# A change to a kernel

A Trainium2 kernel in Tile. Each change is traced through the code before it is run; then its result is given, and at the end why.

## The inputs

From the reference program:

~~~python
kernel_name = 'mk_cond_resid_d1_seqx_r2_324d77'
_drawn_inputs = setup_inputs
def setup_inputs(seed: int=0):
    np.random.seed(seed)
    _w = jnp.asarray
    def _rec_inputs():
        import jax
        import jax.numpy as jnp
        _rk = jax.random.key(seed)
        x = 7.22e-05 + 1 * jax.random.normal(jax.random.fold_in(_rk, 1), (16, 512, 1024), jnp.float32)
        _lenS = 512 - jax.random.randint(jax.random.fold_in(_rk, 7), (16,), 0, max(1, 512 // 4) + 1, jnp.int32)
        _lenS2 = 512 - jax.random.randint(jax.random.fold_in(_rk, 8), (16,), 0, max(1, 512 // 4) + 1, jnp.int32)
        cond_2048 = jax.random.bernoulli(jax.random.fold_in(_rk, 11), 0.5063, (16, 1024)).astype(jnp.float32)
        return (x, cond_2048)
    x, cond_2048 = _rec_inputs()
    def _L0_cond_setup():
        import jax, jax.numpy as jnp
        import numpy as np
        NH = 8
        NEG = -1e+30
        key = jax.random.key(seed)
        k1, k2, k3, k4 = jax.random.split(key, 4)
        B, D, T = (4, 512, 1024)
        x = jax.random.normal(k1, (B, D, T), dtype=jnp.float32)
        mask = jax.random.randint(k2, (B, T), 0, 2).astype(jnp.float32)
        lim = float(np.sqrt(6.0 / (D + D)))
        Wq = jax.random.uniform(k3, (D, D), dtype=jnp.float32, minval=-lim, maxval=lim)
        Wo = jax.random.uniform(k4, (D, D), dtype=jnp.float32, minval=-lim, maxval=lim)
        return {'x': x, 'mask': mask, 'Wq': Wq, 'Wo': Wo}
    _L0_cond_all = _L0_cond_setup()
    _L0_cond_in = {k: v for k, v in _L0_cond_all.items() if k in ('Wq', 'Wo')}
    del _L0_cond_all
    return {'x': x, 'cond_2048': cond_2048, 'L0_cond_Wq': _L0_cond_in['Wq'], 'L0_cond_Wo': _L0_cond_in['Wo']}
def setup_inputs(seed=0):
    import zlib
    import numpy as np
    out = dict(_drawn_inputs(seed))
    spreads = {}
    factors = {}
    for name, (base, spread) in spreads.items():
        noise = np.random.default_rng([zlib.crc32(name.encode()), seed]).standard_normal(out[name].shape)
        drawn = base * np.exp(spread * noise) if base else spread * noise
        out[name] = jnp.asarray(drawn.astype(out[name].dtype))
    for name, factor in factors.items():
        out[name] = (out[name] * factor).astype(out[name].dtype)
    return out
~~~

## The kernel

This version passes the check below. Parts that the changes do not touch are left out, as marked.

~~~python
from contextlib import ExitStack, contextmanager
import numpy as np
import concourse.bacc as bacc
import concourse.bass as bass
import concourse.tile as tile
from concourse import mybir
from concourse.bass_utils import run_bass_kernel_spmd
from concourse.masks import make_identity
F32 = mybir.dt.float32
F32R = mybir.dt.float32r
F16 = mybir.dt.float16
I32 = mybir.dt.int32
AF = mybir.ActivationFunctionType
ALU = mybir.AluOpType
AX = mybir.AxisListType
PS = bass.MemoryType.PSUM
P = 128
D = 512
T = 1024
H = 8
DK = 64
NP = H // 2
DC = D // P
TB = T // P
SCALE = 0.125
NEG = -1.0e30
C = 544
CT = C - 512
CQ = C + 2
HG = H // 2
NB = TB + 1
NMIN = 384
MMAX = 60.0
MMIN = 2.0 ** -13
SX = 256.0
SW = 4096.0
XMAX = 32768.0
WMAX = 16384.0
HPO = 300
FIRST = {544: 40, 528: 54, 512: 0}
class Fast:
    def __init__(self, ctx, tc, x, x_nat, mask_t, wq_t, wo_t, out):
# ... lines 43 to 47 left out
        pool = lambda name, bufs, **k: ctx.enter_context(tc.tile_pool(name=name, bufs=bufs, **k))
        self.const = pool("const", 1)
        self.one = pool("one", 1)
# ... lines 51 to 53 left out
        self.ps_0 = self.begun.enter_context(tc.tile_pool(name="ps_0", bufs=2, space=PS))
        self.ps_w = self.begun.enter_context(tc.tile_pool(name="ps_w", bufs=1, space=PS))
        self.context_out, self.left, self.read = None, [], []
        self.main = lambda: pool("ps_s", 1, space=PS).tile([P, 6, 512], F32, tag="s", name="pss")
# ... lines 58 to 66 left out
    def sb(self, shape, dt, tag, bufs=1):
        return self.one.tile(shape, dt, tag=tag, bufs=bufs, name=tag)
    def pm(self, shape):
        return self.ps_m.tile(shape, F32, tag="m", name="pm")
    def setup(self, mask_t):
        nc, const = self.nc, self.const
        B = self.B
        fixed = self.fixed = lambda name, shape, dt=F32: const.tile(shape, dt, name=name)
# ... lines 75 to 82 left out
        def iota(name, shape, pattern, base=0, mult=0, dt=F32):
            t = fixed(name, shape, dt)
            nc.gpsimd.iota(t, pattern=pattern, base=base, channel_multiplier=mult,
                           allow_small_or_imprecise_dtypes=True)
            return t
# ... lines 88 to 102 left out
        for a in sorted(set(self.wide)):
            k = self.wide.index(a)
            nc.gpsimd.memset(self.cap[:, k:k + self.wide.count(a)], float(a))
        self.later16 = fixed("later16", [P, B - 2, TB], F16)
# ... lines 107 to 132 left out
    def load(self, name, c, half=None, after=None):
        if name not in self.w:
            self.w[name] = tuple(self.fixed("w" + name + k, [P, DC, D], F16) for k in "hl")
        cols = slice(0, D) if half is None else slice(half * D // 2, (half + 1) * D // 2)
        raw = self.sb([P, D], F32, "xa", 13)[:, cols]
        self.once(self.nc.sync.dma_start(out=raw, in_=self.src[name][c * P:(c + 1) * P, cols]), after)
        self.raw[name, c, half] = raw, cols
    def split(self, name, c, half=None):
        nc = self.nc
        raw, cols = self.raw[name, c, half]
        hi, lo = (w[:, c, cols] for w in self.w[name])
        nc.scalar.activation(hi, raw, AF.Copy, scale=SW)
        nc.vector.scalar_tensor_tensor(lo, raw, SW, hi, ALU.mult, ALU.subtract)
# ... lines 146 to 159 left out
        at = self.at16
# ... lines 161 to 167 left out
    def permute(self):
        nc, B = self.nc, self.B - 2
        at, mh = self.at16, self.later16
        each = self.sb([P, B, TB, B], F16, "ch", 2)
        nc.vector.tensor_tensor(each, at.unsqueeze(2).broadcast_to([P, B, TB, B]),
                                mh.rearrange("p b j -> p j b").unsqueeze(1).broadcast_to([P, B, TB, B]), ALU.mult)
        with nc.allow_low_precision(reason="one of the terms is 0 or 1, the others are 0"):
            nc.vector.tensor_reduce(self.later16, each, AX.X, ALU.add)
    def active(self, b0, b1):
        nc = self.nc
        if b0:
            mh = self.later16[:, b0 - 2:b1 - 2]
            self.act = mh, mh
            return
        B = b1 - b0
        mb = self.sb([P, B, TB], F32, "sc", 3)
        nc.vector.tensor_scalar(mb, self.mt[:, b0:b1], 0.5, None, ALU.is_gt)
        mh = self.sb([P, B, TB], F16, "mh")
        nc.vector.tensor_copy(mh, mb)
        self.act = mb, mh
    def slots(self, b0, b1):
        nc = self.nc
        B = b1 - b0
        NC = B * TB
# ... lines 192 to 205 left out
        slot = self.sb([P, NC], F32, "sc", 3)
# ... lines 207 to 226 left out
    def facts(self, b0, b1):
        self.facts_sums(b0, b1)
        self.facts_end(b0, b1)
    def facts_sums(self, b0, b1):
        nc = self.nc
        B = b1 - b0
# ... lines 233 to 249 left out
    def facts_end(self, b0, b1):
        nc = self.nc
        B = b1 - b0
        ok = self.ok[:, b0:b1]
        t = self.sb([P, B], F32, "sc", 3)
        pe = self.pm([P, B])
        nc.tensor.matmul(pe, lhsT=self.on16, rhs=self.whole_masks, start=True, stop=True)
        nc.vector.tensor_scalar(t, pe, float(T), None, ALU.is_equal)
        nc.vector.tensor_tensor(ok, ok, t, ALU.mult)
    def hot(self, b):
        nc = self.nc
        ol = self.st[b]["ol"] = self.sb([P, TB, P], F16, "tmp", 2)
        lo = self.lo[:, b]
        nc.vector.tensor_tensor(ol, self.io128.unsqueeze(1).broadcast_to([P, TB, P]),
                                lo.unsqueeze(2).broadcast_to([P, TB, P]), ALU.is_equal)
    def index(self, b):
# ... lines 266 to 273 left out
        i = s["at"] = nc.vector.tensor_scalar(s["idx"], pi, base, None, ALU.add).ins
        with self.behind(i):
# ... lines 276 to 281 left out
            A = s["A"] = self.wide[b]
# ... lines 283 to 287 left out
    def behind(self, *ins):
        with ExitStack() as st:
            for i in ins:
                st.enter_context(self.tc.issue_after(i))
            yield
    def once(self, dma, after):
        if after is not None:
            self.tc.add_manual_dep(dma.ins, after.name,
                                   mybir.DependencyInfo(mybir.DependencyClass.Sync, mybir.DependencyReason.DATA),
                                   reason="other transfers come first")
    def warm(self, n):
        t = self.ps_w.tile([P, P], F32, tag="av", name="warm")
        with self.behind(self.pe):
            for _ in range(n):
                self.nc.tensor.matmul(t, lhsT=self.on16, rhs=self.on16, start=True, stop=True)
    def needs(self, i, *others):
        for o in others:
            self.tc.add_manual_dep(i, o.name, mybir.DependencyInfo(mybir.DependencyClass.Sync, mybir.DependencyReason.DATA),
                                   reason="the same banks")
    def other_banks(self, i, *others):
        for o in others:
            self.tc.declare_no_dep(i, o, reason="other banks")
    def post(self, transfer, before=None, urgent=True):
        if self.paced:
            (self.urgent if urgent else self.spare).append([before, transfer])
        else:
            if before:
                before()
            transfer()
    def later(self, f):
        if self.paced:
            self.soon.append(f)
        else:
            f()
    def issue(self):
        line = self.urgent or self.spare
        if line:
            before, transfer = line.pop(0)
            if before:
                before()
            transfer()
        if self.spare and self.spare[0][0]:
            self.spare[0][0]()
            self.spare[0][0] = None
    def rows(self, idx, tile):
        n = idx.shape[0]
        with self.behind(*self.pool):
            dma = self.nc.gpsimd.indirect_dma_start(out=tile[:n], out_offset=None, in_=self.x,
                                                    in_offset=bass.IndirectOffsetOnAxis(ap=idx, axis=0))
        self.once(dma, self.beat)
        self.pool = [dma.ins]
        return tile
    def gather(self, b, j):
        self.post(lambda: self.gather_now(b, j))
    def gather_now(self, b, j):
        s = self.st[b]
        if j < 4:
            s["xa"].append(self.rows(s["idx"][:, j:j + 1], self.sb([P, D], F32, "xa", 13)))
        else:
            s["xt"] = self.rows(s["idx"][:s["A"] - 512, 4:5], self.sb([P, D], F32, "xt"))
    def start(self, b):
        s = self.st[b] = {"xa": [], "xx": [], "v": [], "c": [], "nm": [], "corr": [], "xm": []}
        s["ms2"] = self.sb([P, 2 * DC], F32, "ms2", 2)
    def load_half(self, b, k, after=None):
        c, h = k // 2, k % 2
        t = self.sb([P, T // 2], F32, *((("xm", 2), ("ub", 3), ("xi", 8), ("xi", 8))[k // 2 if b < 2 else 0]))
        self.once(self.nc.sync.dma_start(out=t, in_=self.x_nat[b, c * P:(c + 1) * P, h * T // 2:(h + 1) * T // 2]), after)
        self.st[b]["xm"].append(t)
    def sum_half(self, b, k):
        s = self.st[b]
        with self.behind(*self.exp):
            self.nc.scalar.activation(s["xm"][k], s["xm"][k], AF.Copy, accum_out=s["ms2"][:, k:k + 1])
    def load_all(self, b, c, after=None):
        if c == 0:
            self.st[b]["row"] = self.nc.values_load(self.first_row[0:1, b - 2:b - 1], engines=[mybir.EngineType.SP], min_val=0,
                                                    max_val=self.B - 1, skip_runtime_bounds_check_because="a rank's batch is one of all")
        t = self.sb([P, T], F32, "xm", 2)
        src = self.x_nat[bass.ds(self.st[b]["row"], 1), c * P:(c + 1) * P, :].rearrange("o p t -> (o p) t")
        self.once(self.nc.sync.dma_start(out=t, in_=src), after)
        self.st[b]["xm"].append(t)
    def xsplit(self, dst, src, scaled=False):
        nc = self.nc
        with self.tc.high_priority(offset=HPO):
            if scaled:
                nc.vector.tensor_copy(self.xh[dst], src)
                self.xs = nc.vector.tensor_tensor(self.xl[dst], src, self.xh[dst], ALU.subtract).ins
            else:
                nc.scalar.activation(self.xh[dst], src, AF.Copy, scale=SX)
                self.xs = nc.vector.scalar_tensor_tensor(self.xl[dst], src, SX, self.xh[dst], ALU.mult, ALU.subtract).ins
    def range_x(self, b, c):
        nc, s = self.nc, self.st[b]
        if c == 0:
            s["top4"] = self.sb([P, DC], F32, "top4", 2)
        nc.vector.tensor_reduce(s["top4"][:, c:c + 1], self.xh[:, c, :s["A"] + 1], AX.X, ALU.max, apply_absolute_value=True)
        if c == DC - 1:
            nc.vector.tensor_reduce(self.big[:, b:b + 1], s["top4"], AX.X, ALU.max)
    def range_w(self, name, c):
        k = self.B + DC * "qo".index(name) + c
        self.nc.vector.tensor_reduce(self.big[:, k:k + 1], self.w[name][0][:, c, :], AX.X, ALU.max, apply_absolute_value=True)
    def ranges(self):
        nc, B = self.nc, self.B
        ok = self.sb([P, B + 2 * DC], F16, "okr")
        nc.vector.tensor_scalar(ok[:, :B], self.big[:, :B], XMAX, None, ALU.is_le)
        nc.vector.tensor_scalar(ok[:, B:], self.big[:, B:], WMAX, None, ALU.is_le)
        pe = self.pm([P, B + 2 * DC])
        nc.tensor.matmul(pe, lhsT=self.on16, rhs=ok, start=True, stop=True)
        least = self.sb([P, 1], F32, "okl")
        nc.vector.tensor_reduce(least, pe, AX.X, ALU.min)
        nc.vector.tensor_scalar(least, least, float(P), None, ALU.is_equal)
        nc.vector.tensor_scalar(self.ok, self.ok, least, None, ALU.mult)
    def xt(self, b, k):
        nc, s = self.nc, self.st[b]
        A = s["A"]
        n = P if k < 4 else A - 512
        if n:
            x = s["xa"][k] if k < 4 else s["xt"]
            if b == 0:
                pt = self.ps_0.tile([P, 2, D], F32, tag="s", name="pss")[:, 0, :DC * n].rearrange("p (c n) -> p c n", c=DC)
# ... lines 406 to 423 left out
    def query(self, b, e, g):
# ... lines 425 to 427 left out
        A = s["A"]
# ... lines 429 to 437 left out
        with self.tc.high_priority(offset=HPO):
# ... lines 439 to 442 left out
    def qsplit(self, b, e):
        nc, s = self.nc, self.st[b]
        A = s["A"]
# ... lines 446 to 451 left out
        S = C if A > 512 else A
# ... lines 453 to 456 left out
        def spread():
            lo, up = slice(0, DK), slice(DK, P)
            nc.sync.dma_start(out=xx[lo, 0:2, :], in_=hl[lo, 0:2, :])
            nc.sync.dma_start(out=xx[up, 0:2, :], in_=hl[lo, 1:3, :])
            nc.sync.dma_start(out=xx[lo, 2:4, :], in_=hl[up, 0:2, :])
            self.last_xx = nc.sync.dma_start(out=xx[up, 2:4, :], in_=hl[up, 1:3, :]).ins
        self.later(spread)
        s["xx"].append(xx)
    def squares(self, v, dst, act=False, first=False):
        nc = self.nc
        sq = self.sb([P, H, DK], F32, "tmp", 2)[:, :v.shape[1]]
        if act:
            i = nc.scalar.activation(sq, v, AF.Square).ins
            if first:
                self.exp = [i]
        else:
            nc.vector.tensor_tensor(sq, v, v, ALU.mult)
        nc.vector.tensor_reduce(dst, sq, AX.X, ALU.add)
    def value(self, b, e):
        nc, s = self.nc, self.st[b]
        if e == 0:
            s["sd"] = self.sb([P, DC, H], F32, "sd")
        pv = self.pm([P, 4, P])
        for k in range(4):
            if b == 0:
                nc.tensor.transpose(pv[:, k, :], s["q"][:, e, k * P:(k + 1) * P], self.ident)
            else:
                for h in range(2):
                    nc.tensor.matmul(pv[:, k, h * DK:(h + 1) * DK], lhsT=s["xx"][e][:, 2 * h, k * P:(k + 1) * P],
                                     rhs=self.two, start=True, stop=True)
        v = self.sb([P, 4, P], F32, "v", 6)
        with self.tc.high_priority(offset=HPO):
            nc.scalar.copy(v, pv)
        s["v"].append(v)
        self.squares(v.rearrange("p k (h d) -> p (k h) d", h=2), s["sd"][:, e, :], e < 2 if b == 0 else e == 0, b == 0)
    def tail_copy(self, b, g):
        s = self.st[b]
        n = s["A"] - 512
        r = P // n
        self.nc.scalar.copy(self.qt.rearrange("p k r t -> p k (r t)").rearrange("p k (r t) -> p k r t", t=n),
                            s["q"][:, 2 * g:2 * g + 2, 512:512 + n].unsqueeze(2).broadcast_to([P, 2, r, n]))
# ... lines 498 to 519 left out
    def shift(self, b, g):
        self.peaks(b, g)
        self.top(b, g)
        self.bottom(b, g)
    def peaks(self, b, g):
        nc, s = self.nc, self.st[b]
        hs = slice(HG * g, HG * g + HG)
        sm = self.smcol[g][:, :HG]
        nc.vector.tensor_reduce(sm.rearrange("p (e h) -> p e h", h=2),
                                s["sd"][:, 2 * g:2 * g + 2, :].rearrange("p e (k h) -> p e h k", h=2), AX.X, ALU.max)
        if s["A"] > 512:
            nc.vector.tensor_tensor(sm, sm, s["sdt"][:, hs], ALU.max)
    def top(self, b, g):
        nc, s = self.nc, self.st[b]
        pt = self.pm([P, P])
        nc.tensor.transpose(pt, self.smcol[g], self.ident)
        m = s["m"] = self.sb([P, 1], F32, "m", 2)
        with self.tc.high_priority(offset=HPO):
            nc.vector.tensor_reduce(m, pt, AX.X, ALU.max)
# ... lines 539 to 542 left out
        s["at"] = nc.tensor.matmul(pb, lhsT=m.broadcast_to([P, P]), rhs=self.ident[:, :HG], start=True, stop=True).ins
        nm = self.sb([P, HG + 1], F32, "nm", 4)
        with self.tc.high_priority(offset=HPO):
# ... lines 546 to 560 left out
    def means(self, b):
        nc, s = self.nc, self.st[b]
        s["mq"] = self.sb([P, DC], F32, "mq", 3)
        nc.vector.tensor_scalar(s["mq"], s["q"][:, :, s["A"]], SX, None, ALU.mult)
    def tail_scores(self, b, p):
        nc, s = self.nc, self.st[b]
        A = s["A"]
        CH = A // 2
# ... lines 569 to 584 left out
            def spread():
                s["pt"] = self.sb([P, 2, C], F32R, "pt")[:, :, :A]
                half = slice(0, DK), slice(DK, P)
                for k in range(2):
                    nc.sync.dma_start(out=s["pt"][half[k], k, :].bitcast(F32), in_=hi[half[k]].bitcast(F32))
                    nc.sync.dma_start(out=s["pt"][half[1 - k], k, :].bitcast(F32), in_=lo[half[k]].bitcast(F32))
            self.later(spread)
    def scores(self, b, p, u):
        nc, s = self.nc, self.st[b]
        A = s["A"]
# ... lines 595 to 604 left out
        for j, (k, i, at) in enumerate(places):
# ... lines 606 to 640 left out
    def attend(self, b, p, after=None):
        nc, s = self.nc, self.st[b]
        A = s["A"]
        CH = A // 2
# ... lines 645 to 668 left out
    def recip(self, b, p):
        self.recip_sums(b, p)
        self.recip_rows(b, p)
# ... lines 672 to 687 left out
    def recip_rows(self, b, p):
# ... lines 689 to 692 left out
        with self.tc.high_priority(offset=HPO):
            nc.vector.tensor_copy(rr, pt[:10])
        rd = self.dram.tile([10, P], F32, tag="rd", name="rd")
        nc.sync.dma_start(out=rd, in_=rr)
        A = s["A"]
# ... lines 698 to 702 left out
    def norm(self, b, p):
# ... lines 704 to 719 left out
        A = s["A"]
# ... lines 721 to 732 left out
    def product(self, ch, cl, cols, po=None, es=range(DC)):
        nc = self.nc
        if po is None:
            po = self.pm([P, D])
        wh, wl = self.w["o"]
        for e in es:
            for k, (a, w) in enumerate(((ch, wh), (ch, wl), (cl, wh))):
                mm = nc.tensor.matmul(po[:cols.stop - cols.start], lhsT=a[:, e, cols], rhs=w[:, e, :],
                                      start=(e == 0 and k == 0), stop=(e == DC - 1 and k == 2))
                self.other_banks(mm.ins, *self.read)
        return po
    def plus(self, x, po):
        return self.nc.vector.scalar_tensor_tensor(x, po, 1.0 / (SX * SW), x, ALU.mult, ALU.add).ins
    def project(self, b, i, *part):
        s = self.st[b]
        po = self.product(s["ch"], s["cl"], slice(i * P, (i + 1) * P), *part)
        x = s["xa"][i]
        with self.tc.high_priority(offset=HPO):
            read = self.plus(x, po)
        if part and i:
            self.read.append(read)
        self.scatter(s["idx"][:, i:i + 1], x)
    def late(self, b, j, tag="xi", bufs=8):
        self.post(lambda: self.late_now(b, j, *(("xg", 1) if j == 4 else (tag, bufs))), urgent=j == 4)
    def late_now(self, b, j, tag, bufs):
        s = self.st[b]
        idx = s["tails"][:len(self.group[b]) * CT] if j == 4 else s["idx"][:P if j < 8 else T - self.kept[b] - 3 * P, j:j + 1]
        s.setdefault("xi", {})[j] = self.rows(idx, self.sb([P, D], F32, tag, bufs)), idx
# ... lines 761 to 765 left out
        po = self.product(*s["ct"], slice(0, m), *part)
        if m > n:
            us = self.sb([P, D], F32, "tmp", 2)
            nc.scalar.activation(us[n:m], po[n:m], AF.Copy, scale=1.0 / (SX * SW))
            self.spread(group, [us[k:k + 1, :] for k in range(n, m)])
        x, idx = s["xi"][4]
        self.plus(x[:n], po[:n])
        self.scatter(idx, x[:n])
    def project_means(self, b):
        nc = self.nc
        group = self.group[b]
        n = len(group)
        m = self.sb([P, 2, NP, n], F16, "um")
        for k, o in enumerate(group):
            mq = self.st[o]["mq"]
            nc.vector.tensor_copy(m[:, 0, :, k], mq)
            nc.vector.tensor_tensor(m[:, 1, :, k], mq, m[:, 0, :, k], ALU.subtract)
        po = self.product(m[:, 0], m[:, 1], slice(0, n))
        us = self.sb([P, D], F32, "tmp", 2)
        nc.scalar.activation(us[:n], po[:n], AF.Copy, scale=1.0 / (SX * SW))
        self.spread(group, [us[k:k + 1, :] for k in range(n)])
    def spread(self, group, rows):
        nc = self.nc
        ud = self.dram.tile([len(group), D], F32, tag="ud", name="ud")
        for k, row in enumerate(rows):
            nc.sync.dma_start(out=ud[k:k + 1, :], in_=row)
        for k, o in enumerate(group):
            ub = self.st[o]["ub"] = self.sb([P, D], F32, "ub", 3)
            nc.sync.dma_start(out=ub, in_=ud[k:k + 1, :].broadcast_to([P, D]))
    def rest(self, b, j):
        s = self.st[b]
        def add():
            x, idx = s["xi"][j]
            n = idx.shape[0]
            self.once(self.nc.vector.tensor_tensor(x[:n], x[:n], s["ub"][:n], ALU.add), self.beat)
        def leave():
            x, idx = s["xi"][j]
            self.scatter_now(idx, x[:idx.shape[0]])
        self.post(leave, add, False)
    def scatter(self, idx, x):
        self.post(lambda: self.scatter_now(idx, x))
    def scatter_now(self, idx, x):
        with self.behind(*(() if self.pool and self.pool[0] in self.scatters else self.pool)):
            dma = self.nc.gpsimd.indirect_dma_start(out=self.out, out_offset=bass.IndirectOffsetOnAxis(ap=idx, axis=0),
                                                    in_=x, in_offset=None)
        self.once(dma, self.beat)
        i = dma.ins
        self.tc.declare_no_dep(i, group="scatter", reason="the slots of all batches are different rows")
        self.tc.add_to_no_dep_group("scatter", i)
        self.scatters.append(i)
        self.pool = [i]
    def last(self, b):
        for f in self.soon:
            f()
        self.soon = []
        while self.urgent or self.spare:
            self.issue()
        self.paced = False
        s = self.st[b]
        pos = [self.pm([P, D])] + [self.ps[:, k, :] for k in range(3)]
        chunk = lambda i: slice(i * P, (i + 1) * P)
        self.recip_sums(b, 3)
        self.product(s["ch"], s["cl"], chunk(0), pos[0], range(3))
        self.recip_rows(b, 3)
        self.attend(b, 3)
        for i in range(1, 4):
            self.product(s["ch"], s["cl"], chunk(i), pos[i], range(3))
        self.norm(b, 3)
        self.read = []
        for i in range(4):
            self.project(b, i, pos[i], range(3, DC))
    def run(self, flag):
        B = self.B
        L = lambda f, *a: lambda: f(*a)
        S = [(p, i) for p in range(NP) for i in range(4)]
        S.insert(1, (0, None))
        S.insert(10, (1, None))
        N = len(S)
        def xt(n):
            return [(0.45, L(self.xt, n, c)) for c in range(4)] + [(0.25, L(self.xt, n, 4))]
        def query(n, e, g):
            u = [(1.37, L(self.query, n, e, g))]
            return u + [(0, L(self.qsplit, n, e))] if g else u
        def value(n, e):
            return [(0.45, L(self.value, n, e))]
        def project(o, *i):
            return [(2.6, L(self.project, o, k)) for k in i]
        self.group = {}
        ends = list(range(B - 3, -1, -3))[::-1] + [B - 1]
        tails, rests = {}, {}
        for i, e in enumerate(ends):
            g = list(range(ends[i - 1] + 1 if i else 0, e + 1))
            for k, b in enumerate(g):
                self.group[b] = g
                rests.setdefault(min(e + 1 + (k if e < B - 3 else k // 2), B - 1), []).append(b)
            tails[e + 1] = e
        for b in range(2):
            self.start(b)
        for c in range(DC):
            self.load("q", c, 0)
        self.active(0, 2)
        self.slots(0, 2)
        self.warm(36)
        self.hot(0)
        self.index(0)
        for j in range(5):
            self.gather(0, j)
        for k in range(2 * DC):
            self.load_half(0, k)
        for k in range(2 * DC):
            self.sum_half(0, k)
        with self.behind(self.st[0]["at"]):
            for c in range(DC):
                self.split("q", c, 0)
            with self.tc.high_priority(offset=HPO):
                self.order()
            self.setup2()
        self.warm(60)
        for k in range(3):
            self.xt(0, k)
            self.warm(8)
        for c in range(DC):
            self.load("q", c, 1, self.pe)
        def index1():
            with self.behind(self.last_xs):
                self.hot(1)
                self.index(1)
        g1 = [(0, L(self.gather, 1, j)) for j in range(5)]
        def rest1():
            with self.behind(self.last_xx):
                for k in range(DC, 2 * DC):
                    self.load_half(1, k)
        def shift0():
            with self.tc.high_priority(offset=HPO):
                self.shift(0, 0)
        first = query(0, 0, 0) + xt(0)[3:] + [(0, L(self.facts, 0, 2))] + query(0, 1, 0) + query(0, 0, 1)
        first += [(0, index1)] + value(0, 0) + g1[:1] + query(0, 1, 1)[:1] + g1[1:2]
        first += [(0, L(self.split, "q", c, 1)) for c in range(DC)]
        first += [(0, lambda k=k: self.load_half(1, k, self.last_xt)) for k in range(DC)] + [(0, rest1)]
        first += value(0, 1) + [(0, L(self.tail_copy, 0, 0)), (0, L(self.value_tail, 0, 0))] + query(0, 2, 0) + g1[2:3] + query(0, 2, 1)[:1] + g1[3:4]
        first += [(0, L(self.sum_half, 1, k)) for k in range(3)] + [(0, shift0)]
        for _, f in first:
            f()
        with self.behind(self.st[0]["top"]):
            for _, f in query(0, 1, 1)[1:] + query(0, 2, 1)[1:]:
                f()
        first_top = self.st[0]["top"]
        self.begun.close()
        self.ps = self.main()
        def apart(f, *a):
            def run():
                with self.behind(first_top):
                    f(*a)
            return run
        self.paced = True
        begin = g1[4:] + [(1.5, lambda: None)] + query(0, 3, 0) + value(0, 2) + query(0, 3, 1)
        begin += [(0, L(self.tail_copy, 0, 1)), (0, L(self.means, 0))] + xt(1)[:2] + value(0, 3)
        begin += [(0.25, L(self.value_tail, 0, 1))]
        begin += [(0, L(self.load, "o", c, None, first_top)) for c in range(DC)]
        begin += [(0, apart(self.range_x, 0, c)) for c in range(DC)] + [(0, apart(self.range_w, "q", c)) for c in range(DC)]
        groups = [(2, 4), (4, 8), (8, 11), (11, B - 2), (B - 2, B)]
        todo, carry = [], []
        if True:
            for b in range(B + 1):
                o, n = b - 1, b + 1
                if b == B:
                    self.last(o)
                    break
                free, sums, rows, third, tail, rest = {}, [], [], [], [], []
                if b:
                    sums, rows, third = [(0, L(self.recip_sums, o, 3))], [(0.1, L(self.recip_rows, o, 3))], [(0, L(self.norm, o, 3))]
                if n < B:
                    if b in tails:
                        free[0] = [L(self.late, o, 4)]
                        tail = [(2.6, L(self.project_tail, o))]
                    for x in rests.get(b, []):
                        free.setdefault(0, []).extend(L(self.late, x, j) for j in range(5, 9))
                        rest += [(0, L(self.rest, x, j)) for j in range(5, 9)]
                second = [(0, L(self.norm, o, 2))] if b else []
                P_ = (lambda *i: project(o, *i)) if b else (lambda *i: [])
                vt = lambda o, g: [(0.25, L(self.value_tail, o, g))] if self.wide[o] > 512 else []
                pk, tp, bt = ((lambda o, g, f=f, c=c: [(c, L(f, o, g))]) for f, c in ((self.peaks, 0), (self.top, 0.1), (self.bottom, 0.1)))
                new = [g for g in groups if b == g[0] - 2], [g for g in groups if b == g[0] - 1]
                if n < B:
                    q, x, v = (lambda e, g: query(n, e, g)), xt(n)[2 if b == 0 else 0:], (lambda e: [(0.25, L(self.value, n, e))])
                    tc, tv = ((lambda g, f=f, c=c: [(c, L(f, n, g))]) for f, c in ((self.tail_copy, 0), (self.value_tail, 0.25)))
                    rng = [(0, L(self.range_x, n, c)) for c in range(DC)]
                    ahead = b + 2 < B
                    hot, index = ([(c, L(f, b + 2))] if ahead else [] for f, c in ((self.hot, 0), (self.index, 0.2)))
                    take = [(0, L(self.gather, b + 2, j)) for j in range(5 if self.wide[b + 2] > 512 else 4)] if ahead else []
                    if self.wide[n] == 512:
                        tc = tv = lambda g: []
                    if b:
                        pre = [(0, L(self.active, *g)) for g in new[0]]
                        post = [(0.3, L(self.slots, *g)) for g in new[0]] + [(0, L(self.facts_sums, *g)) for g in new[1]]
                        end = [(0.1, L(self.facts_end, *g)) for g in new[1]]
                        plan = {(0, 0): sums + x[:2], (1, 1): carry, (2, 0): second + x[2:3], (2, 1): x[3:4] + vt(b, 1),
                                (3, 0): x[4:] + value(b, 3) + q(0, 0), (3, 1): pk(b, 1) + pre + q(0, 1),
                                (4, 0): rows + post + tp(b, 1), (4, 1): q(1, 0), (5, 1): bt(b, 1) + third,
                                (7, 0): q(1, 1) + tc(0), (7, 1): tail + P_(0), (8, 0): v(0) + tv(0) + end + rest + rng[:2],
                                (10, 1): P_(1), (11, 0): hot + rng[2:],
                                (12, 0): P_(2), (12, 1): q(2, 0) + index, (13, 0): v(1) + take,
                                (14, 1): pk(n, 0) + tp(n, 0), (16, 0): q(2, 1) + q(3, 0), (16, 1): bt(n, 0),
                                (17, 0): q(3, 1) + v(2) + tc(1) + [(0, L(self.means, n))]}
                        carry = P_(3)
                    else:
                        m = sums + x + pk(b, 1)
                        for g in new[0]:
                            m += [(0, apart(self.permute)), (0, L(self.active, *g))]
                        m += q(0, 0) + tp(b, 1) + bt(b, 1) + q(0, 1)
                        for g in new[0]:
                            m += [(0.3, L(self.slots, *g))]
                        m += hot + q(1, 0) + index + q(1, 1) + take
                        m += rng[:2] + tc(0) + v(0) + tv(0) + rng[2:] + q(2, 0) + v(1)
                        m += q(2, 1) + pk(n, 0) + tp(n, 0) + q(3, 0) + bt(n, 0)
                        m += q(3, 1) + v(2) + tc(1) + [(0, L(self.means, n))]
                    if b == 0:
                        k = next(k for k, (c, f) in enumerate(m) if f is index[0][1])
                        for c in range(DC):
                            m.insert(k + 1 + 3 * c, (0, L(self.split, "o", c)))
                else:
                    places = [("xi", 8), ("xa", 13)]
                    come = [[L(self.late, x, j, *places[k % 2]) for j in range(5, 9)] for k, x in enumerate(rests[b])]
                    leave = [[L(self.rest, x, j) for j in range(5, 9)] for x in rests[b]]
                    free[0] = come[0]
                    for c, l in zip(come[1:] + [[]], leave):
                        free[0] += c + l
                    plan = {(0, 0): sums, (0, 1): second, (1, 1): carry, (3, 0): value(b, 3) + pk(b, 1) + rows,
                            (3, 1): [(0, L(self.project_means, b))],
                            (4, 0): tp(b, 1), (5, 1): bt(b, 1) + third, (7, 0): P_(0), (11, 0): P_(1), (13, 0): [(0, self.ranges)],
                            (14, 1): P_(2), (16, 1): P_(3)}
                if b == 1:
                    plan[12, 1] += [(0, L(self.range_w, "o", c)) for c in range(DC)]
                if b == 0:
                    m = begin + m
                if b + 2 < B:
                    self.start(b + 2)
                    for c in range(DC):
                        at = 3 * c + (0 if b else 4)
                        free.setdefault(at, []).append(L(self.load_all, b + 2, c, None if b else first_top))
                        free.setdefault(at + 4, []).append(L(self.sum_half, b + 2, c))
                if b == 0:
                    for k in range(2 * DC):
                        free.setdefault(1 + k // 3, []).append(L(self.sum_half, 1, k))
                share = [(0, 0) if i is None else ((0, 0.3), (0.4, 0.4), (1.3, 1.3), (1.2, 1.2))[i] for _, i in S]
                unit = sum(c for c, _ in m) / sum(map(sum, share)) if b == 0 else 0
                done, goal, pos = 0.0, 0.0, 0
                def fill(st, half):
                    nonlocal done, goal, pos
                    if b:
                        for _, f in plan.get((st, half), []):
                            f()
                        return
                    part, end = share[st][half], st == N - 1 and half == 0
                    goal += part * unit
                    while pos < len(m) and (end or (part and done + m[pos][0] / 2 <= goal)):
                        m[pos][1]()
                        done += m[pos][0]
                        pos += 1
                for st, (p, i) in enumerate(S):
                    soon, self.soon = self.soon, []
                    for f in soon + free.get(st, []):
                        f()
                    if i is None:
                        if self.wide[b] > 512:
                            self.tail_scores(b, p)
                    elif i % 2 == 0:
                        self.scores(b, p, i // 2)
                    fill(st, 0)
                    if i == 0:
                        for f in todo:
                            f(self.last_xt if p == 0 and b + 1 < B else self.beat)
                        todo = []
                    for _ in range(1 + (i == 0) if b < B - 2 else -(-len(self.urgent + self.spare) // (N - st))):
                        self.issue()
                    fill(st, 1)
                    if i == 3:
                        todo.append(lambda after=None, b=b, p=p: self.attend(b, p, after))
                        if p < 3:
                            free.setdefault(st + 2, []).append(L(self.recip_sums, b, p))
                            free.setdefault(st + 3, []).append(L(self.recip_rows, b, p))
                            if p < 2 or b == B - 1:
                                free.setdefault(min(st + 7, N - 1), []).append(L(self.norm, b, p))
                self.st.pop(b - 4, None)
        bad = self.const.tile([1, 1], F32, name="bad")
        self.nc.vector.tensor_reduce(bad, self.ok[0:1, :], AX.X, ALU.add)
        self.nc.vector.tensor_scalar(flag, bad, -1.0, float(B), ALU.mult, ALU.add)
def general_batch(tc, pools, consts, b, x, mask, out):
    nc = tc.nc
    big, wrk, small, ps_s, ps_t, ps_o = pools
    ident, wq, wo = consts
    bs = bass.ds(b, 1)
    xt = big.tile([P, TB, D], F32, name="g_xt")
    nc.sync.dma_start(out=xt, in_=x[bs].rearrange("o (j p) d -> p (o j) d", p=P))
    cm = big.tile([P, T], F32, name="g_cm")
    nc.scalar.dma_start(out=cm, in_=mask[bs].broadcast_to([P, T]))
    rm = small.tile([P, TB], F32, name="g_rm")
    with nc.allow_non_contiguous_dma(reason="mask by token"):
        nc.scalar.dma_start(out=rm, in_=mask[bs].rearrange("o (j p) -> p (o j)", p=P))
    neg = big.tile([P, T], F32, name="g_neg")
    nc.vector.tensor_scalar(neg, cm, -1.0, -NEG, ALU.add, ALU.mult)
    xT = big.tile([P, DC, T], F32, name="g_xT")
    for c in range(DC):
        for g in range(2):
            pt = ps_t.tile([P, 4, P], F32, name="g_pt")
            for k in range(4):
                nc.tensor.transpose(pt[:, k, :], xt[:, 4 * g + k, c * P:(c + 1) * P], ident)
            nc.vector.tensor_copy(xT[:, c, g * 512:(g + 1) * 512], pt.rearrange("p k t -> p (k t)"))
    qT = big.tile([P, DC, T], F32, name="g_qT")
    for e in range(DC):
        for g in range(2):
            pq = ps_o.tile([P, 512], F32, name="g_po")
            for c in range(DC):
                nc.tensor.matmul(pq, lhsT=wq[:, c, e * P:(e + 1) * P], rhs=xT[:, c, g * 512:(g + 1) * 512],
                                 start=(c == 0), stop=(c == DC - 1))
            nc.scalar.copy(qT[:, e, g * 512:(g + 1) * 512], pq)
    v = big.tile([P, TB, D], F32, name="g_v")
    for j in range(TB):
        pt = ps_t.tile([P, 4, P], F32, name="g_pt")
        for e in range(DC):
            nc.tensor.transpose(pt[:, e, :], qT[:, e, j * P:(j + 1) * P], ident)
        nc.vector.tensor_copy(v[:, j, :], pt.rearrange("p k t -> p (k t)"))
    for i in range(TB):
        ctx = wrk.tile([P, D], F32, name="g_ctx")
        for h in range(H):
            r0, e = (h % 2) * DK, h // 2
            ps = ps_s.tile([P, T], F32, name="g_ps")
            for g in range(2):
                nc.tensor.matmul(ps[:, g * 512:(g + 1) * 512], lhsT=qT[r0:r0 + DK, e, i * P:(i + 1) * P],
                                 rhs=qT[r0:r0 + DK, e, g * 512:(g + 1) * 512], start=True, stop=True)
            lg = wrk.tile([P, T], F32, name="g_lg")
            nc.vector.scalar_tensor_tensor(lg, ps, SCALE, cm, ALU.mult, ALU.mult)
            nc.vector.tensor_tensor(lg, lg, neg, ALU.add)
            nc.vector.tensor_scalar(lg, lg, rm[:, i:i + 1], None, ALU.mult)
            mx = small.tile([P, 1], F32, name="g_mx")
            nc.vector.tensor_reduce(mx, lg, AX.X, ALU.max)
            nmx = small.tile([P, 1], F32, name="g_nmx")
            nc.vector.tensor_scalar(nmx, mx, -1.0, None, ALU.mult)
            z = small.tile([P, 1], F32, name="g_z")
            p = wrk.tile([P, T], F32, name="g_p")
            nc.scalar.activation(p, lg, AF.Exp, bias=nmx, scale=1.0, accum_out=z)
            rz = small.tile([P, 1], F32, name="g_rz")
            nc.vector.reciprocal(rz, z)
            pT = wrk.tile([P, TB, P], F32, name="g_pT")
            for g in range(2):
                pt = ps_t.tile([P, 4, P], F32, name="g_pt")
                for k in range(4):
                    nc.tensor.transpose(pt[:, k, :], p[:, (4 * g + k) * P:(4 * g + k + 1) * P], ident)
                nc.scalar.copy(pT[:, 4 * g:4 * g + 4, :], pt)
            pc = ps_o.tile([P, DK], F32, name="g_pc")
            for j in range(TB):
                nc.tensor.matmul(pc, lhsT=pT[:, j, :], rhs=v[:, j, h * DK:(h + 1) * DK],
                                 start=(j == 0), stop=(j == TB - 1))
            nc.vector.tensor_scalar(ctx[:, h * DK:(h + 1) * DK], pc, rz, None, ALU.mult)
        cT = wrk.tile([P, 4, P], F32, name="g_cT")
        pt = ps_t.tile([P, 4, P], F32, name="g_pt")
        for e in range(DC):
            nc.tensor.transpose(pt[:, e, :], ctx[:, e * P:(e + 1) * P], ident)
        nc.scalar.copy(cT, pt)
        po = ps_o.tile([P, 512], F32, name="g_po")
        for e in range(DC):
            nc.tensor.matmul(po, lhsT=cT[:, e, :], rhs=wo[:, e, :], start=(e == 0), stop=(e == DC - 1))
        ot = wrk.tile([P, D], F32, name="g_ot")
        nc.vector.tensor_tensor(ot, po, xt[:, i, :], ALU.add)
        nc.sync.dma_start(out=out[bs, i * P:(i + 1) * P, :].rearrange("o p d -> (o p) d"), in_=ot)
def general(tc, x, mask, wq_t, wo_t, out, B):
    nc = tc.nc
    xb = x.rearrange("(b t) d -> b t d", t=T)
    ob = out.rearrange("(b t) d -> b t d", t=T)
    with ExitStack() as c:
        pool = lambda name, bufs, **k: c.enter_context(tc.tile_pool(name=name, bufs=bufs, **k))
        k = pool("g_k", 1)
        pools = (pool("g_big", 1), pool("g_wrk", 2), pool("g_small", 4),
                 pool("g_pss", 1, space=PS), pool("g_pst", 2, space=PS), pool("g_pso", 2, space=PS))
        ident = k.tile([P, P], F32, name="g_ident")
        make_identity(nc, ident)
        wq = k.tile([P, DC, D], F32, name="g_wq")
        nc.sync.dma_start(out=wq, in_=wq_t.rearrange("(c p) e -> p c e", p=P))
        wo = k.tile([P, DC, D], F32, name="g_wo")
        nc.scalar.dma_start(out=wo, in_=wo_t.rearrange("(c p) e -> p c e", p=P))
        with tc.For_i(0, B, 1) as b:
            general_batch(tc, pools, (ident, wq, wo), b, xb, mask, ob)
def attention_kernel(tc, x, x_nat, mask_t, mask, wq_t, wo_t, out):
    nc = tc.nc
    B = x.shape[0] // T
    with tc.tile_pool(name="flag", bufs=1) as fp:
        flag = fp.tile([1, 1], I32, name="flag")
        with ExitStack() as ctx:
            fast = Fast(ctx, tc, x, x_nat, mask_t, wq_t, wo_t, out)
            fast.run(flag)
        bad = nc.values_load(flag, min_val=0, max_val=B)
        with tc.If(bad > 0):
            first = nc.vector.memset(flag, 0)
            for i in fast.scatters:
                tc.add_manual_dep(first.ins, i.name, mybir.DependencyInfo(mybir.DependencyClass.Sync, mybir.DependencyReason.DATA),
                                  reason="the rows are written again")
            general(tc, x, mask, wq_t, wo_t, out, B)
def arrays_of(x, cond_2048, L0_cond_Wq, L0_cond_Wo):
    B = x.shape[0]
    return {
        "x_in": np.ascontiguousarray(np.transpose(x, (0, 2, 1))).reshape(B * T, D),
        "x_nat_in": np.ascontiguousarray(x),
        "mask_t_in": np.ascontiguousarray(np.transpose(cond_2048.reshape(B, TB, P), (2, 0, 1))),
        "mask_in": np.ascontiguousarray(cond_2048),
        "wq_in": np.ascontiguousarray(np.transpose(L0_cond_Wq)),
        "wo_in": np.ascontiguousarray(np.transpose(L0_cond_Wo)),
    }
def kernel(x, cond_2048, L0_cond_Wq, L0_cond_Wo):
    nc = bacc.Bacc("TRN2", target_bir_lowering=False, num_devices=1, dynamic_dma_scratch_size=4096)
    arrays = arrays_of(x, cond_2048, L0_cond_Wq, L0_cond_Wo)
    aps = [nc.dram_tensor(n, a.shape, mybir.dt.from_np(a.dtype), kind="ExternalInput").ap() for n, a in arrays.items()]
    out = nc.dram_tensor("y_out", arrays["x_in"].shape, F32, kind="ExternalOutput").ap()
    with tile.TileContext(nc) as tc:
        attention_kernel(tc, *aps, out)
    r = run_bass_kernel_spmd(nc, [arrays], core_ids=[0])
    B, d, t = x.shape
    return np.ascontiguousarray(np.transpose(r.results[0]["y_out"].reshape(B, t, d), (0, 2, 1)))
~~~

## The check

Each version is built for the chip and then run in the instruction-level simulator with its race detector on. The run must end, and the outputs must be finite and agree with the reference within bounds. A version can fail by a data race, a semaphore race, a deadlock, NaN or inf, wrong values, a read of memory that it has not written, or a refusal by the build. The simulator fills memory that was never written with NaN and refuses most reads of bytes that still belong to an earlier tile. Tile gives a tile its slot at its first write; tiles of one tag take their slots in the order in which the code first writes them, while other ready work may be reordered; a deadlock over slots is found when the kernel is built.

## Change 1, to the kernel above

~~~diff
--- before.py
+++ after.py
@@ -963,9 +963,9 @@
                                 (3, 0): x[4:] + value(b, 3) + q(0, 0), (3, 1): pk(b, 1) + pre + q(0, 1),
                                 (4, 0): rows + post + tp(b, 1), (4, 1): q(1, 0), (5, 1): bt(b, 1) + third,
                                 (7, 0): q(1, 1) + tc(0), (7, 1): tail + P_(0), (8, 0): v(0) + tv(0) + end + rest + rng[:2],
-                                (10, 1): P_(1), (11, 0): hot + rng[2:],
-                                (12, 0): P_(2), (12, 1): q(2, 0) + index, (13, 0): v(1) + take,
-                                (14, 1): pk(n, 0) + tp(n, 0), (16, 0): q(2, 1) + q(3, 0), (16, 1): bt(n, 0),
+                                (10, 1): hot + q(2, 0), (11, 0): rng[2:],
+                                (12, 0): P_(1), (12, 1): index + v(1), (13, 0): take[:3] + q(2, 1),
+                                (14, 1): pk(n, 0) + tp(n, 0), (16, 0): P_(2) + take[3:] + q(3, 0), (16, 1): bt(n, 0),
                                 (17, 0): q(3, 1) + v(2) + tc(1) + [(0, L(self.means, n))]}
                         carry = P_(3)
                     else:
~~~

### Trace

1. Inventory; one hunk, only the `plan` used for 1 <= b <= 14.
 - `(10, 1)`: P_(1) leaves, `hot` and q(2,0) enter (tag `tmp`, PSUM via `pm`).
 - `(11, 0)`: only rng[2:] stays (`top4`, `xh`, `big`).
 - `(12, 0)`: P_(1) replaces P_(2) (`ch`, `cl`, `xa`, scatter).
 - `(12, 1)`: `index`, then v(1) (`idx`, tags `v`, `tmp`).
 - `(13, 0)`: take[:3] (`xa`, 13 slots) and q(2,1) with its `qsplit` (`xx`).
 - `(16, 0)`: P_(2), take[3:] (`xa`, `xt`), q(3,0).

2. Step table from `S.insert(1, (0, None))` and `S.insert(10, (1, None))`: 0=(0,0), 1=tail, 2..4=(0,1..3), 5..8=pair 1 i 0..3, 9=(2,0), 10=tail, 11..13=(2,1..3), 14..17=pair 3. N=18. `scores` runs at 0,3 / 5,7 / 9,12 / 14,16. An `attend` is traced at 5, 9, 14 and at step 0 of the next batch.

3. Does every piece still run once? P_(0) at 7, P_(1) at 12, P_(2) at 16, P_(3) in `carry`. take[:3]+take[3:] gives 4 or 5 gathers. q(2,0), q(2,1), v(1), hot, index and rng[2:] each appear once. Nothing is dropped.

4. Can the `xa` slots cycle? Entering step 12 of b=1, batches 0, 1 and 2 hold 12 of 13 slots. Gathers for batch 3 need the spare plus slots from batch 0. `scatter` and `gather` both append to `self.urgent`, and `line.pop(0)` is FIFO. Order: scatter 0, scatter 1, g0, g1, g2, scatter 2, g3, g4. g0 takes the spare, g1 and g2 take the slots of scatters 0 and 1, and g3 takes that of scatter 2. Each release precedes its claim. P_(3) at `(1, 1)` of the next batch restores the spare.

5. Pacing: are gathered tiles present in Python and in issue order before `xt`? The rate is `1 + (i == 0)`. Step 13 issues g0, step 14 g1 and g2, step 16 scatter 2, step 17 g3. g4 remains for step 0 of the next batch, where two are issued; it is at the head, ahead of any late(o,4). Readers: x[:2] at (0,0) use `s["xa"][0]` and `[1]`, x[2:3] at (2,0), x[3:4] at (2,1), x[4:] at (3,0) uses `s["xt"]`. g3 is appended before step 2 and g4 before step 3.

6. Edge trips. At b=13 the gathers for batch 15, g0 to g3 alone, follow step 5, and b=14 begins with `-(-len(...) // (N - st))`, at least 1. At b=14 `ahead` is false, so `take`, `hot` and `index` are empty and both slices are legal. At b=15 the other plan is used. The `xt` tag has one slot; its previous reader, xt(n,4), is at (3,0), far before g4.

7. Names: `index` at (12,1) sets `idx` and `A` before take at (13,0). `hot` reads `self.lo[:, b]`; the `slots` call for a new group stays at (4,0), ahead of (10,1).

8. Does `ol` survive? It is one of two `tmp` slots, and hot..index is longer now: recip_rows(b,1) and norm(b,0), both from `free` at step 11, fall between. v(1), whose `squares` takes `tmp`, follows index, and value(n,0) and project_tail precede hot. No printed `tmp` claim lies in the gap. Parts of `norm`, `recip_rows`, `scores` and `index` are left out; two `tmp` claims held at once there could close a cycle, but no printed line shows one.

9. Is the `xx` claim by qsplit(n,2) too early? At (13,0), scores(b,2,1) was traced at step 12 and tail_scores(b,1) at step 10, while the value readers of batch b ended at (3,0). If `xx` has one slot per pair, the pair-2 slot's traced readers are already in the order. Its spread runs as `soon` at step 14, before value(n,2) at 17. The tag's count is left out.

10. `v` with 6 slots: at (12,1) attend(b,0) and attend(b,1) are traced, leaving b2, b3, n0 and n1: four. `sd` is claimed at v(0), and peaks(n,0) at (14,1) comes after v(1).

11. `ch`/`cl` of batch o now live to (16,0); P_(3) already read them in the next batch, so the lifetime's end is unchanged. norm(o,3) at (5,1) wrote them before P_(0). q(2,0) reads `xh`/`xl` after x[4:] and before the next batch's xsplit. tail_copy(n,1) and means at (17,0) still follow q(3,1) and its predecessors.

12. Forecast: the FIFO keeps every `xa` release before its claim, and all readers follow their producers. The riskiest access is g3 claiming the slot of P_(2), closed by P_(2) standing before take[3:] in `(16, 0)` with `line.pop(0)`. The remaining risk is a slot cycle through unseen `tmp` or `xx` claims. A pass is expected.

Verdict before the run: it passes the check (chance of passing: 80 in 100).

### Result

The version passed the check.

## Why change 1 passed

A near version deadlocked:

~~~text
DeadlockException: Deadlock detected!
Tile xa_2345 (needed by I-2348, InstDMACopy from kernel.py::335) is waiting for a slot of tag 'xa' (without tag= or offset=, a tile's tag is its name) of pool 'one' (bufs=13); all of that tag's slots are held by xa_1354, xa_1423, xa_1427, xa_1457, xa_2265, xa_2319, xa_2323, xa_233, xa_237, xa_561, xa_580, xa_645, xa_664.
Tile cth_3118 (needed by I-3120, InstTensorCopy from kernel.py::718) is waiting for a slot of tag 'cth' (without tag= or offset=, a tile's tag is its name) of pool 'one' (bufs=1); all of that tag's slots are held by cth_1178.
[cut]
~~~

From that version to this one:

~~~diff
--- before.py
+++ after.py
@@ -965,6 +965,6 @@
                                 (7, 0): q(1, 1) + tc(0), (7, 1): tail + P_(0), (8, 0): v(0) + tv(0) + end + rest + rng[:2],
                                 (10, 1): hot + q(2, 0), (11, 0): rng[2:],
-                                (12, 0): P_(1), (12, 1): index + v(1), (13, 0): take + q(2, 1),
-                                (14, 1): pk(n, 0) + tp(n, 0), (16, 0): P_(2) + q(3, 0), (16, 1): bt(n, 0),
+                                (12, 0): P_(1), (12, 1): index + v(1), (13, 0): take[:3] + q(2, 1),
+                                (14, 1): pk(n, 0) + tp(n, 0), (16, 0): P_(2) + take[3:] + q(3, 0), (16, 1): bt(n, 0),
                                 (17, 0): q(3, 1) + v(2) + tc(1) + [(0, L(self.means, n))]}
                         carry = P_(3)
~~~

The tight resource is tag `xa`, with 13 slots. When `take` is posted at (13,0) of batch b, chunks 0 and 1 of batch o have had their scatters issued. Batches b and n hold 4 slots each and chunks 2 and 3 of o hold 2, so 10 are held and 3 are free. `take[:3]` claims exactly those three. The fourth `xa` gather needs chunk 2's slot, which is released only after `P_(2)` and its scatter. In (16,0), `P_(2) + take[3:]` posts that scatter first. Gathers and scatters share `self.urgent`, emptied by `line.pop(0)`, so the release precedes the claim.

The near version posts all of `take` at (13,0) and `P_(2)` at (16,0). Its fourth gather finds 2+4+4+3 = 13 held. Chunk 2's scatter is later in the FIFO and is also tied behind the last gather by `self.behind(...)` on `self.pool`, so the wait is a cycle. The message fits: a `kernel.py::335` InstDMACopy waits for `xa` with 13 holders. Which holder is chunk 2 is not named; the `cth` wait is likely a consequence. The rule comes from the code's FIFO and chain; the message confirms the slot limit. The build found it, so no program reaches a chip.

The trace in hindsight. Step 4 decided it, with step 5's issue schedule: scatter 2 precedes g3, the claim the near version got wrong. One count in step 4 is false: "Entering step 12 of b=1, batches 0, 1 and 2 hold 12 of 13 slots". Chunk 0's scatter was issued at step 8, so 11 are held and 2 are free; scatter 1 makes 3, used by g0 to g2. The ordering conclusion stands. Step 8 (`tmp`), step 9 (`xx` count) and step 10 (what `attend` reads of `v`) rested partly on left-out lines. The pass settles that the build finds no slot cycle through them. The trace named no definite second fault.

To carry over. When projections and gathers are moved in a paced plan, count the held slots of their shared tag at each claim, and check that the scatter releasing the needed slot is posted to the FIFO before the gather that claims it.
